# Per-tile hand-over of the expert buffers and a reordered Vector-engine schedule in the final FFN stage

A Trainium2 kernel in raw Bass, reviewed for correctness before it was run.

## The reference

~~~python
import numpy as np
import jax
import jax.numpy as jnp
def _softmax(x, axis=-1):
    return jax.nn.softmax(x, axis=axis)
def _gelu(x):
    return jax.nn.gelu(x, approximate=True)
def _silu(x):
    return jax.nn.silu(x)
def _sigmoid(x):
    return jax.nn.sigmoid(x)
def _layernorm(x, axis=-1, eps=1e-05):
    m = jnp.mean(x, axis=axis, keepdims=True)
    v = jnp.var(x, axis=axis, keepdims=True)
    return (x - m) / jnp.sqrt(v + eps)
def _scatter_add(tgt, idx, src, axis=0):
    return tgt.at[idx].add(src)
def _segment_sum(src, seg, n):
    return jax.ops.segment_sum(src, seg, n)
kernel_name = 'mk_macaron_d1_jaxref_r4_12f82f'
def setup_inputs(seed: int=0):
    np.random.seed(seed)
    _w = jnp.asarray
    def _L0_attn_setup():
        import jax, jax.numpy as jnp
        import numpy as np
        import math
        B, T, E, H = (4, 512, 256, 16)
        D = E // H
        rng = jax.random.key(seed)
        k1, k2, k3, k4, k5 = jax.random.split(rng, 5)
        scale_w = 1.0 / math.sqrt(E)
        return {'query': jax.random.normal(k1, (B, T, E), jnp.float32), 'key': jax.random.normal(k2, (B, T, E), jnp.float32), 'value': jax.random.normal(k3, (B, T, E), jnp.float32), 'in_proj_weight': jax.random.normal(k4, (3 * E, E), jnp.float32) * scale_w, 'out_proj_weight': jax.random.normal(k5, (E, E), jnp.float32) * scale_w}
    _L0_attn_in = _L0_attn_setup()
    def _L0_ffn_setup():
        import jax, jax.numpy as jnp
        import numpy as np
        E = 8
        K = 2
        D = 256
        B, N = (4, 1024)
        DC = 128
        key = jax.random.key(seed)
        ks = jax.random.split(key, 6)
        x = jax.random.normal(ks[0], (B, N, D), jnp.float32)
        cond = jax.random.normal(ks[1], (B, N, DC), jnp.float32)
        mask = jnp.ones((B, N), jnp.float32)
        W_shared = jax.random.normal(ks[2], (D, D), jnp.float32) * 0.02
        W_expert = jax.random.normal(ks[3], (D, D), jnp.float32) * 0.02
        W_gate = jax.random.normal(ks[4], (D, E - 1), jnp.float32) * 0.02
        bias = jnp.zeros((D,), jnp.float32)
        return dict(x=x, cond=cond, mask=mask, W_shared=W_shared, W_expert=W_expert, W_gate=W_gate, bias=bias)
    _L0_ffn_in = _L0_ffn_setup()
    _d = {'L0_attn_query': _L0_attn_in['query'], 'L0_attn_key': _L0_attn_in['key'], 'L0_attn_value': _L0_attn_in['value'], 'L0_attn_in_proj_weight': _L0_attn_in['in_proj_weight'], 'L0_attn_out_proj_weight': _L0_attn_in['out_proj_weight'], 'L0_ffn_cond': _L0_ffn_in['cond'], 'L0_ffn_mask': _L0_ffn_in['mask'], 'L0_ffn_W_shared': _L0_ffn_in['W_shared'], 'L0_ffn_W_expert': _L0_ffn_in['W_expert'], 'L0_ffn_W_gate': _L0_ffn_in['W_gate'], 'L0_ffn_bias': _L0_ffn_in['bias']}
    _x0 = _d['L0_attn_query']
    _d['L0_attn_query'] = jax.random.normal(jax.random.fold_in(jax.random.key(seed), 1), (8, 1024, 256), dtype=_x0.dtype)
    del _x0
    return _d
def reference(L0_attn_query, L0_attn_key, L0_attn_value, L0_attn_in_proj_weight, L0_attn_out_proj_weight, L0_ffn_cond, L0_ffn_mask, L0_ffn_W_shared, L0_ffn_W_expert, L0_ffn_W_gate, L0_ffn_bias):
    def _L0_attn_ref(query, key, value, in_proj_weight, out_proj_weight):
        import jax, jax.numpy as jnp
        import numpy as np
        import math
        B, T, E, H = (4, 512, 256, 16)
        D = E // H
        b, t, e = query.shape
        qkv = jnp.einsum('bte,fe->btf', query, in_proj_weight).reshape(b, t, 3, H, D)
        q = jnp.transpose(qkv[:, :, 0], (0, 2, 1, 3))
        k = jnp.transpose(qkv[:, :, 1], (0, 2, 1, 3))
        v = jnp.transpose(qkv[:, :, 2], (0, 2, 1, 3))
        q = q / math.sqrt(D)
        scores = jnp.einsum('bhqd,bhkd->bhqk', q, k)
        pos = jnp.arange(t)
        causal = pos[:, None] >= pos[None, :]
        scores = jnp.where(causal[None, None], scores, jnp.float32(-jnp.inf))
        attn = jax.nn.softmax(scores, axis=-1)
        out = jnp.einsum('bhqk,bhkd->bhqd', attn, v)
        out = jnp.transpose(out, (0, 2, 1, 3)).reshape(b, t, e)
        out = jnp.einsum('bte,fe->btf', out, out_proj_weight)
        return out
    def _L0_ffn_ref(x, cond, mask, W_shared, W_expert, W_gate, bias):
        import jax, jax.numpy as jnp
        import numpy as np
        E = 8
        K = 2
        D = 256
        B, N = (4, 1024)
        DC = 128
        b, n, d = x.shape
        T = b * n
        xf = x.reshape(T, d)
        scores = jax.nn.softmax(xf @ W_gate, axis=-1)
        expert_weights, _ = jax.lax.top_k(scores, K)
        expert_weights = expert_weights / expert_weights.sum(-1, keepdims=True)
        expert_indices = (jnp.arange(T * K) % E).reshape(T, K)
        te = expert_indices.reshape(-1)
        w = expert_weights.reshape(-1)
        capacity = K * T // E
        order = jnp.argsort(te, stable=True)
        sorted_e = te[order]
        hist = jnp.bincount(te, length=E)
        starts = jnp.concatenate([jnp.zeros((1,), hist.dtype), jnp.cumsum(hist)[:-1]])
        pos = jnp.arange(T * K) - starts[sorted_e]
        valid = pos < capacity
        dest = jnp.where(valid, sorted_e * capacity + pos, E * capacity)
        tok = order // K
        gathered = jnp.zeros((E * capacity + 1, d), x.dtype).at[dest].set(xf[tok])
        gathered = gathered[:-1]
        y = gathered @ W_expert.T
        contrib = w[order][:, None] * y[jnp.minimum(dest, E * capacity - 1)]
        moe_out = jnp.zeros((T, d), x.dtype).at[tok].add(jnp.where(valid[:, None], contrib, 0.0))
        shared = xf @ W_shared.T
        out = (shared + moe_out + bias).reshape(b, n, d)
        return out
    x = L0_attn_query
    x = x + 0.5 * _L0_ffn_ref(_layernorm(x, axis=-1), L0_ffn_cond, L0_ffn_mask, L0_ffn_W_shared, L0_ffn_W_expert, L0_ffn_W_gate, L0_ffn_bias)
    x = x + _L0_attn_ref(_layernorm(x, axis=-1), L0_attn_key, L0_attn_value, L0_attn_in_proj_weight, L0_attn_out_proj_weight)
    x = x + 0.5 * _L0_ffn_ref(_layernorm(x, axis=-1), L0_ffn_cond, L0_ffn_mask, L0_ffn_W_shared, L0_ffn_W_expert, L0_ffn_W_gate, L0_ffn_bias)
    return x
_drawn_inputs = setup_inputs
def setup_inputs(seed=0):
    import zlib
    import numpy as np
    out = dict(_drawn_inputs(seed))
    spreads = {'L0_ffn_bias': (0.0, 0.1)}
    factors = {}
    for name, (base, spread) in spreads.items():
        noise = np.random.default_rng([zlib.crc32(name.encode()), seed]).standard_normal(out[name].shape)
        drawn = base * np.exp(spread * noise) if base else spread * noise
        out[name] = jnp.asarray(drawn.astype(out[name].dtype))
    for name, factor in factors.items():
        out[name] = (out[name] * factor).astype(out[name].dtype)
    return out
~~~

## The kernel before

This version passed the check below.

Parts that the change does not touch are left out, as marked.

~~~python
from contextlib import ExitStack
import concourse.bass as bass
from concourse import mybir
F32 = mybir.dt.float32
F32R = mybir.dt.float32r
BF16 = mybir.dt.bfloat16
ALU = mybir.AluOpType
ACT = mybir.ActivationFunctionType
AX = mybir.AxisListType
P = 128
B, T, E = 8, 1024, 256
H, D = 16, 16
NEXP = 7
EPS = 1e-5
CHUNK = 512
TPC = CHUNK // P
NCHUNK = B * T // CHUNK
KC = E // P
GH = 4
NG = B * H // GH
GPB = H // GH
KT = T // P
BANK = 512
YL = E + NEXP + 1
W_QK, W_V, W_SH, W_EX, W_OUT = 0, 2 * E, 3 * E, 4 * E, 4 * E + YL
WCOLS = W_OUT + E
SROWS = 4 * D
SROWS_M = SROWS + 2
NBUF = 3
AHEAD = 3
MASKED = -1.0e38
SLOTS = [
# ... lines 33 to 42 left out
NSLOT = len(SLOTS)
TILES = NSLOT * GH
DIAG = [[off for j, q0, n, off in s if q0 == j * P] for s in SLOTS]
DIAG_SLOTS = [s for s in range(NSLOT) if DIAG[s]]
LOW_DONE, HIGH_DONE = 4, 8
MAX_SLOTS = [
# ... lines 49 to 58 left out
EARLY = (B - 1) * H
SB = 3
M_BANK = 1
class Arena:
    def __init__(self, nc, ctx, hold=None):
        self.nc, self.ctx, self.hold = nc, ctx, hold
    def sb(self, name, shape, dt=F32):
        return self.ctx.enter_context(self.nc.sbuf_tensor(name, shape, dt))
    def sem(self, name):
        return self.ctx.enter_context(self.nc.semaphore(name))
# ... lines 69 to 75 left out
class Hold:
    COLS = 8
# ... lines 78 to 89 left out
GATE_LINKS = 10
# ... lines 91 to 140 left out
        for ch in range(KC):
            for t in range(TPC):
                if ch == 0:
                    pe.wait_ge(self.xn_ready, k * TPC + t + 1)
                last = pe.transpose(self.banks["T"][ch][:, t * P:(t + 1) * P],
                                    src[:, t, ch * P:(ch + 1) * P], ident[:])
            last.then_inc(self.t_ready, 1)
    def act_high(self, act, k):
        for ch in range(KC):
            act.wait_ge(self.t_ready, k * KC + ch + 1)
            act.copy(self.xh[:, ch, :], self.banks["T"][ch][:]).then_inc(self.xh_ready, 1)
    def dve_low(self, dve, k):
        for ch in range(KC):
            dve.wait_ge(self.xh_ready, k * KC + ch + 1)
            dve.tensor_tensor(self.xl[:, ch, :], self.banks["T"][ch][:], self.xh[:, ch, :].bitcast(F32),
                              ALU.subtract).then_inc(self.xl_ready, 1)
    def tile(self, t):
        cols = slice(t * P, (t + 1) * P)
        return [self.xh[:, ch, cols] for ch in range(KC)], [self.xl[:, ch, cols] for ch in range(KC)]
    def whole(self):
        return [self.xh[:, ch, :] for ch in range(KC)], [self.xl[:, ch, :] for ch in range(KC)]
class Experts:
    def __init__(self, ar, name, w, banks, ln):
        self.w, self.banks, self.ln = w, banks, ln
        sb, sem = (lambda n, s, d=F32: ar.sb(f"{name}_{n}", s, d)), (lambda n: ar.sem(f"{name}_{n}"))
        self.xb = sb("xb", [P, TPC, E])
        self.acc = sb("acc", [P, TPC, E])
        self.yl = sb("yl", [P, TPC, YL])
        self.lmax = sb("lmax", [P, TPC])
        self.dl = sb("dl", [P, TPC, NEXP])
        self.ex = sb("ex", [P, TPC, 8])
        self.top = sb("top", [P, TPC, 8])
        self.den = sb("den", [P, TPC])
        self.rden = sb("rden", [P, TPC])
        self.w2 = sb("w2", [P, TPC, 2])
        self.wsum = sb("wsum", [P, TPC])
        self.ffn_ready = sem("ffn_ready")
        self.yl_ready = sem("yl_ready")
        self.acc_ready = sem("acc_ready")
        self.xb_ready = sem("xb_ready")
        self.gate_chain = sem("gate_chain")
        self.ex_ready = sem("ex_ready")
        self.out_ready = sem("out_ready")
    def pe_tile(self, pe, k, t):
        n = k * TPC + t
        sh, ex = self.banks["F"][t % 2]
        if t == 0:
            pe.wait_ge(self.ln.xl_ready, k * KC + KC)
        if not (k is FIRST and t < 2):
            pe.wait_ge(self.yl_ready, n - 1)
            pe.wait_ge(self.acc_ready, n - 1)
        lh, ll = self.ln.tile(t)
        wh, wl = self.w
        cols = slice(W_EX, W_EX + YL)
        project(pe, ex[:, 0:YL], lh, ll, [wh[:, ch, cols] for ch in range(KC)], [wl[:, ch, cols] for ch in range(KC)])
        cols = slice(W_SH, W_SH + E)
        project(pe, sh[:, 0:E], lh, ll, [wh[:, ch, cols] for ch in range(KC)],
                [wl[:, ch, cols] for ch in range(KC)]).then_inc(self.ffn_ready, 1)
    def act_tile(self, act, k, t, first=False):
        act.wait_ge(self.ffn_ready, k * TPC + t + 1)
        if t == 0 and not first:
            act.wait_ge(self.out_ready, k * TPC)
        act.mul(self.yl[:, t, :], self.banks["F"][t % 2][1][:, 0:YL], 0.5).then_inc(self.yl_ready, 1)
    def dve_tile(self, dve, k, t):
        dve.wait_ge(self.ffn_ready, k * TPC + t + 1)
        dve.wait_ge(self.xb_ready, k * TPC + t + 1)
        dve.scalar_tensor_tensor(out=self.acc[:, t, :], in0=self.banks["F"][t % 2][0][:, 0:E], scalar=0.5,
                                 in1=self.xb[:, t, :], op0=ALU.mult, op1=ALU.add).then_inc(self.acc_ready, 1)
    def dve_logits(self, dve, k):
        ch = Chain(dve, self.gate_chain, k * GATE_LINKS)
        dve.wait_ge(self.yl_ready, k * TPC + TPC)
        logits = self.yl[:, :, E:E + NEXP]
        ch(dve.tensor_reduce(self.lmax[:], logits, AX.X, ALU.max))
        ch(dve.tensor_tensor(self.dl[:], logits, self.lmax[:].unsqueeze(2).to_broadcast([P, TPC, NEXP]), ALU.subtract))
    def dve_gate(self, dve, k):
        ch = Chain(dve, self.gate_chain, k * GATE_LINKS)
        ch.n = 2
        dve.wait_ge(self.ex_ready, k + 1)
        self.ln.hold.dve(dve, 2)
        for t in range(TPC):
            last = dve.max(self.top[:, t, :], self.ex[:, t, :])
            if t < TPC - 1:
                last.then_inc(self.gate_chain, 1)
                ch.n += 1
        ch(last)
        ch(dve.tensor_tensor(self.den[:], self.top[:, :, 0], self.top[:, :, 1], ALU.add))
        ch(dve.reciprocal(self.rden[:], self.den[:]))
        ch(dve.tensor_tensor(self.w2[:], self.top[:, :, 0:2], self.rden[:].unsqueeze(2).to_broadcast([P, TPC, 2]), ALU.mult))
        ch(dve.tensor_tensor(self.wsum[:], self.w2[:, :, 0], self.w2[:, :, 1], ALU.add))
        assert ch.n == GATE_LINKS
    def act_exp(self, act, k):
        act.wait_ge(self.gate_chain, k * GATE_LINKS + 2)
        act.activation(self.ex[:, :, 0:NEXP], self.dl[:], ACT.Exp, scale=2.0).then_inc(self.ex_ready, 1)
    def dve_out(self, dve, k, t, out):
        if t == 0:
            dve.wait_ge(self.acc_ready, k * TPC + TPC)
        dve.scalar_tensor_tensor(out=out[:, t, :], in0=self.yl[:, t, 0:E], scalar=self.wsum[:, t:t + 1],
                                 in1=self.acc[:, t, :], op0=ALU.mult, op1=ALU.add).then_inc(self.out_ready, 1)
    def pool_xb(self, pool, k, x, hbias, first=False):
        if not first:
            pool.wait_ge(self.acc_ready, k * TPC)
        for t in range(TPC):
            pool.tensor_tensor(self.xb[:, t, :], x[:, t, :], hbias[:], ALU.add).then_inc(self.xb_ready, 1)
class _First(int):
    pass
FIRST = _First(0)
def stage_a(nc, psum, const, io, scratch):
    ident, mhalf, zero, hbias, wh, wl, hold = const
    with ExitStack() as ctx:
        ar = Arena(nc, ctx, hold)
        banks = {"T": psum[0:2], "F": [psum[2:4], psum[4:6]], "Q": psum[6:8]}
        x = ar.sb("a_x", [P, TPC, E])
        x1 = ar.sb("a_x1", [P, TPC, E])
        qk = ar.sb("a_qk", [P, 2 * KC, 2, CHUNK], F32R)
        v = ar.sb("a_v", [P, TPC, E])
        stage = ar.sb("a_stage", [P, KC, WCOLS])
        brow = ar.sb("a_brow", [P, E])
        ln1 = Ffn(ar, "a_ln1", (wh, wl), banks, zero)
        ln2 = Ffn(ar, "a_ln2", (wh, wl), banks, zero, 1)
        ffn = Experts(ar, "a_ffn", (wh, wl), banks, ln1)
        w_loaded = ar.sem("w_loaded")
        pad_ready = ar.sem("pad_ready")
        w_ready = ar.sem("w_ready")
        b_ready = ar.sem("b_ready")
        c_ready = ar.sem("c_ready")
        x_loaded = ar.sem("x_loaded")
        x1_stored = ar.sem("x1_stored")
        qk_stored = ar.sem("qk_stored")
        v_stored = ar.sem("v_stored")
        qkv_ready = ar.sem("qkv_ready")
        qh_ready = ar.sem("qh_ready")
        ql_ready = ar.sem("ql_ready")
        NQK, QKV = 2 * KC, 2 * KC + TPC // 2
        PROJ = [("qk", 0), ("qk", 1), ("v", 0), ("v", 1), ("qk", 2), ("qk", 3)]
        PROJ_EARLY = 3
        proj_bank = [*banks["F"][0], *banks["F"][1], *banks["Q"]]
        block = ctx.enter_context(nc.Block())
        @block.sync
        def _(sp):
            for src, col in io["weights"]:
                n = src.shape[1]
                sp.dma_start(stage[:, :, col:col + n], src.rearrange("(k p) n -> p k n", p=P)).then_inc(w_loaded, 16)
            sp.dma_start(brow[:], io["bias"].rearrange("(a n) -> a n", a=1).to_broadcast([P, E])).then_inc(w_loaded, 16)
            def load(c):
                sp.dma_start(x[:], io["x"][bass.ds(c, 1)].rearrange("a p t e -> p (a t) e")).then_inc(x_loaded, 16)
            def store_x1(c):
                sp.wait_ge(ffn.out_ready, c * TPC + TPC)
                sp.dma_start(scratch["x1"][bass.ds(c, 1)].rearrange("a p t e -> p (a t) e"), x1[:]).then_inc(x1_stored, 16)
            def store_qkv(c):
                for j in range(NQK):
                    sp.wait_ge(ql_ready, c * NQK + j + 1)
                    dst = scratch["qk"][bass.ds(c // 2, 1), j // KC, :, (j % KC) * P:(j % KC + 1) * P, bass.ds(c % 2, 1)]
                    sp.dma_start(dst.rearrange("a q r f n -> r (a q) (f n)"), qk[:, j, :, :].bitcast(F32)).then_inc(qk_stored, 16)
                sp.wait_ge(qh_ready, c * QKV + QKV)
                sp.dma_start(scratch["v"][bass.ds(c, 1)].rearrange("a t p e -> p (a t) e"), v[:]).then_inc(v_stored, 16)
            def step(c, prev, nxt2):
                if nxt2:
                    sp.wait_ge(ln1.xn_ready, c * TPC + 2 * TPC)
                    sp.wait_ge(ffn.xb_ready, c * TPC + 2 * TPC)
                    load(c + 2)
                store_x1(c)
                if prev:
                    store_qkv(c - 1)
# ... lines 304 to 307 left out
            step(0, False, True)
            with sp.Fori(1, NCHUNK - 2) as c:
                step(c, True, True)
            step(NCHUNK - 2, True, False)
            step(NCHUNK - 1, True, False)
            store_qkv(NCHUNK - 1)
            sp.wait_ge(x1_stored, NCHUNK * 16)
            sp.wait_ge(qk_stored, NCHUNK * NQK * 16)
            sp.wait_ge(v_stored, NCHUNK * 16)
        @block.gpsimd
        def _(pool):
            pool.memset(ident[:], 0.0).then_inc(c_ready, 1)
            pool.memset(mhalf[:], -0.5).then_inc(c_ready, 1)
            pool.memset(zero[:], 0.0).then_inc(c_ready, 1)
            pool.memset(ffn.ex[:], 0.0).then_inc(c_ready, 1)
            pool.memset(stage[:, :, W_EX + E + NEXP:W_EX + YL], 0.0).then_inc(pad_ready, 1)
            pool.wait_ge(c_ready, 4)
            pool.affine_select(out=ident[:], in_=ident[:], compare_op=ALU.not_equal, fill=1.0, base=0,
                               pattern=[[-1, P]], channel_multiplier=1).then_inc(c_ready, 1)
            pool.wait_ge(x_loaded, 16)
            pool.wait_ge(b_ready, 1)
            ln1.pool_rstd(pool, 0, mhalf, first=True)
            ffn.pool_xb(pool, 0, x, hbias, first=True)
            def step(c, nxt):
                if nxt:
                    ln1.pool_rstd(pool, c + 1, mhalf)
                    ffn.pool_xb(pool, c + 1, x, hbias)
                ln2.pool_rstd(pool, c, mhalf, first=(c is FIRST))
            step(FIRST, True)
            with pool.Fori(1, NCHUNK - 1) as c:
                step(c, True)
            step(NCHUNK - 1, False)
        @block.scalar
        def _(act):
            act.preload_act_table(ACT.Exp)
            act.wait_ge(x_loaded, 16)
            ln1.act_normalise(act, 0, x, first=True)
            ln1.act_high(act, 0)
            def high(c, j, first):
                kind, i = PROJ[j]
                act.wait_ge(qkv_ready, c * QKV + j + 1)
                if kind == "v":
                    if not first:
                        act.wait_ge(v_stored, c * 16)
                    act.copy(v[:, 2 * i:2 * i + 2, :], proj_bank[j][:].rearrange("p (t e) -> p t e", t=2)).then_inc(qh_ready, 1)
                else:
                    if not first:
                        act.wait_ge(qk_stored, c * NQK * 16)
                    act.mul(qk[:, i, 0, :], proj_bank[j][:], 0.25 if i < KC else 1.0).then_inc(qh_ready, 1)
            def step(c, prev, nxt, prev_first=False):
                first = c is FIRST
                def norm2(*tiles):
                    if prev:
                        ln2.act_normalise(act, FIRST if prev_first else c - 1, x1, prev_first, tiles)
                def norm1(*tiles):
                    if nxt:
                        ln1.act_normalise(act, c + 1, x, False, tiles)
                norm2(0)
                ffn.act_tile(act, c, 0, first)
                norm2(1, 2)
                ffn.act_tile(act, c, 1)
                norm2(3)
                ffn.act_tile(act, c, 2)
                if prev:
                    ln2.act_high(act, c - 1)
                norm1(0)
                ffn.act_tile(act, c, 3)
                norm1(1)
                ffn.act_exp(act, c)
                norm1(2, 3)
                if prev:
                    for j in range(PROJ_EARLY):
                        high(c - 1, j, prev_first)
                if nxt:
                    ln1.act_high(act, c + 1)
                if prev:
                    for j in range(PROJ_EARLY, QKV):
                        high(c - 1, j, prev_first)
            step(FIRST, False, True)
            step(1, True, True, True)
            with act.Fori(2, NCHUNK - 1) as c:
                step(c, True, True)
            step(NCHUNK - 1, True, False)
            ln2.act_normalise(act, NCHUNK - 1, x1)
            ln2.act_high(act, NCHUNK - 1)
            for j in range(QKV):
                high(NCHUNK - 1, j, False)
        @block.vector
        def _(dve):
            dve.wait_ge(w_loaded, 16 * (len(io["weights"]) + 1))
            dve.wait_ge(pad_ready, 1)
            dve.tensor_scalar(hbias[:], brow[:], 0.5, None, ALU.mult).then_inc(b_ready, 1)
            dve.tensor_copy(wh[:], stage[:]).then_inc(w_ready, 1)
            dve.wait_ge(w_ready, 1)
            dve.tensor_tensor(wl[:], stage[:], wh[:].bitcast(F32), ALU.subtract).then_inc(w_ready, 1)
            def low(c, i):
                j = PROJ.index(("qk", i))
                dve.wait_ge(qh_ready, c * QKV + j + 1)
                dve.scalar_tensor_tensor(out=qk[:, i, 1, :], in0=proj_bank[j][:], scalar=0.25 if i < KC else 1.0,
                                         in1=qk[:, i, 0, :].bitcast(F32), op0=ALU.mult,
                                         op1=ALU.subtract).then_inc(ql_ready, 1)
            def step(c, prev, nxt):
                ffn.dve_tile(dve, c, 0)
                if nxt:
                    dve.wait_ge(x_loaded, c * 16 + 32)
                    for t in (0, 1):
                        ln1.dve_stats(dve, c + 1, t, x)
                ffn.dve_tile(dve, c, 1)
                if nxt:
                    for t in (2, 3):
                        ln1.dve_stats(dve, c + 1, t, x)
                    ln1.dve_aggregate(dve, c + 1)
                ffn.dve_tile(dve, c, 2)
                if prev:
                    ln2.dve_low(dve, c - 1)
                ffn.dve_tile(dve, c, 3)
                ffn.dve_logits(dve, c)
                ffn.dve_gate(dve, c)
                if prev:
                    low(c - 1, 0)
                    dve.wait_ge(x1_stored, c * 16)
                    dve.wait_ge(ln2.xn_ready, c * TPC)
                for t in range(TPC):
                    ffn.dve_out(dve, c, t, x1)
                    if t:
                        dve.wait_ge(ffn.out_ready, c * TPC + t)
                        ln2.dve_stats(dve, c, t - 1, x1)
                dve.wait_ge(ffn.out_ready, c * TPC + TPC)
                ln2.dve_stats(dve, c, TPC - 1, x1)
                ln2.dve_aggregate(dve, c, first=(c is FIRST))
                if prev:
                    low(c - 1, 1)
                if nxt:
                    ln1.dve_low(dve, c + 1)
                if prev:
                    low(c - 1, 2)
                    low(c - 1, 3)
            dve.wait_ge(x_loaded, 16)
            for t in range(TPC):
# ... lines 447 to 454 left out
            for i in range(NQK):
                low(NCHUNK - 1, i)
        @block.tensor
        def _(pe):
            def qkv(c, js, first=False, last=False):
                th, tl = ln2.whole()
                for j in js:
# ... lines 462 to 467 left out
                    elif j in (0, 2):
                        pe.wait_ge(ffn.yl_ready, c * TPC + TPC + 3 + j // 2)
                        pe.wait_ge(ffn.acc_ready, c * TPC + TPC + 3 + j // 2)
                    elif j == 4 and not first:
                        pe.wait_ge(ql_ready, c * NQK)
                    bank = proj_bank[j]
# ... lines 474 to 477 left out
                    else:
                        cols = slice(W_V, W_V + E)
                        for t in (2 * i, 2 * i + 1):
                            lh, ll = ln2.tile(t)
                            done = project(pe, bank[:, (t % 2) * E:(t % 2 + 1) * E], lh, ll,
                                           [wh[:, ch, cols] for ch in range(KC)], [wl[:, ch, cols] for ch in range(KC)])
                        done.then_inc(qkv_ready, 1)
            def step(c, prev, nxt, prev_first=False):
                if prev and not prev_first:
                    pe.wait_ge(ql_ready, c * NQK - 2 * NQK + 2)
                ffn.pe_tile(pe, c, 0)
                if prev and not prev_first:
                    pe.wait_ge(qh_ready, c * QKV - 2 * QKV + 4)
                ffn.pe_tile(pe, c, 1)
# ... lines 492 to 495 left out
                if prev:
                    qkv(c - 1, range(PROJ_EARLY), prev_first)
                if nxt:
                    ln1.pe_transpose(pe, c + 1, ident)
                if prev:
                    qkv(c - 1, range(PROJ_EARLY, QKV), prev_first)
            pe.wait_ge(c_ready, 5)
            pe.wait_ge(w_ready, 2)
# ... lines 504 to 511 left out
def stage_b(nc, psum, const, scratch):
    ident, _, zero, *_, hold = const
    with ExitStack() as ctx:
# ... lines 515 to 551 left out
        STACK = 16 * 8
        ND = len(DIAG_SLOTS)
        class Group:
# ... lines 555 to 565 left out
            def first(self):
                return isinstance(self.r, int) and self.k == 0
        def groups(eng, step):
            step(Group(0, 0), False)
# ... lines 570 to 627 left out
        def _(pool):
# ... lines 629 to 644 left out
            def step(g, last):
                for s in DIAG_SLOTS:
# ... lines 647 to 652 left out
                    ins.then_inc(p_masked, 1)
                    if s == LOW_DONE and not last:
                        expand_v(g.next(1))
            expand_v(Group(0, 0))
            groups(pool, step)
        @block.scalar
        def _(act):
# ... lines 660 to 670 left out
            def exp(g, s):
                if not (g.first and s < NBUF):
                    act.wait_ge(pv_done, g.at(NSLOT, s - NBUF + 1))
                for h in range(GH):
# ... lines 675 to 677 left out
            def step(g, last):
                for s in range(NSLOT):
                    exp(g, s)
                    if s == 2 and not g.first:
                        out_o(g.next(-1), 1)
                    if s == NSLOT - AHEAD and not last:
                        out_m(g.next(1))
                    if s == LOW_DONE + 3:
# ... lines 686 to 694 left out
        def _(dve):
# ... lines 696 to 698 left out
            def maxima(g, a):
                for h in range(GH):
                    t = a * GH + h
                    dve.wait_ge(m_tile, g.at(TILES, t + 1))
                    if not (g.first and t < SB):
                        dve.wait_ge(m_read, g.at(TILES, t - SB + 1))
                    hold.dve(dve, t % 4)
# ... lines 706 to 742 left out
        def _(pe):
# ... lines 744 to 748 left out
            def max_tile(g, a, h):
                t = a * GH + h
                if t == 0:
                    pe.wait_ge(stacked[g.buf], g.turn(STACK, STACK))
                if not (g.first and t < SB):
                    pe.wait_ge(m_read, g.at(TILES, t - SB + 1))
                if t == GH and not g.first:
                    pe.wait_ge(m_out, g.at(1))
                for i, k0, n, off in MAX_SLOTS[a]:
# ... lines 758 to 760 left out
            def score_tile(g, s, h):
                t = s * GH + h
                if t == 0:
                    pe.wait_ge(m_placed[g.buf], g.turn(16, 16))
                if not (g.first and t < SB):
                    pe.wait_ge(p_ready, g.at(TILES, t - SB + 1))
                for j, q0, n, off in SLOTS[s]:
# ... lines 768 to 770 left out
            def values(g, s):
# ... lines 772 to 774 left out
                if s == 0:
                    pe.wait_ge(vx_ready, g.at(1, 1))
                if s < 2 and not g.first:
                    pe.wait_ge(o_out, g.at(2, s - 1))
                for j, q0, n, off in SLOTS[s]:
                    half, col = q0 // BANK, q0 % BANK
                    for h in range(GH):
                        last = pe.matmul(o_bank[half][2 * D * h:2 * D * (h + 1), col:col + n], vx[g.buf][:, j, h, :],
                                         probs[:, s % NBUF, h, off:off + n], start=(j == 0),
                                         stop=(s in (LOW_DONE, HIGH_DONE) and half == (s == HIGH_DONE)),
                                         tile_position=(0, 2 * D * h))
                last.then_inc(pv_done, 1)
            def step(g, last):
                for s in range(NSLOT):
                    for h in range(GH):
                        score_tile(g, s, h)
                        if not last:
# ... lines 792 to 794 left out
                            else:
                                max_tile(g.next(2), a - NSLOT, h)
                    if s == NSLOT - AHEAD and not last:
                        turn_m(g.next(1))
                    if s >= 2:
# ... lines 800 to 815 left out
def stage_c(nc, psum, const, io, scratch):
    ident, mhalf, zero, hbias, wh, wl, hold = const
    with ExitStack() as ctx:
# ... lines 819 to 844 left out
        LOADS = 16 * 2 * KC
        block = ctx.enter_context(nc.Block())
        @block.sync
        def _(sp):
# ... lines 849 to 858 left out
            def store(c):
                sp.wait_ge(ffn.out_ready, c * TPC + TPC)
                sp.dma_start(io["out"][bass.ds(c, 1)].rearrange("a p t e -> p (a t) e"), out[:]).then_inc(stored, 16)
            def step(c, prev2, nxt, nxt2):
                if nxt2:
                    sp.wait_ge(on_ready, c * KC + 2 * KC)
                    load_o(c + 2)
                if nxt:
                    sp.wait_ge(x2_ready, c * TPC + TPC)
                    load_x1(c + 1)
                if prev2:
                    store(c - 2)
            load_o(0)
            load_x1(0)
            sp.dma_start(den[:], scratch["o_rows"][EARLY:B * H, D].rearrange("h f (q n) -> h (f q) n", n=T * H // P)).then_inc(den_loaded, 16)
            sp.wait_ge(on_ready, KC)
            load_o(1)
            step(0, False, True, True)
            sp.wait_ge(r_ready, 1)
            sp.dma_start(scratch["r"][EARLY:B * H, :].rearrange("h (q n) -> (h q) n", n=T * H // P), den[:]).then_inc(r_stored, 16)
            sp.wait_ge(r_stored, 16)
            step(1, False, True, True)
            with sp.Fori(2, NCHUNK - 2) as c:
                step(c, True, True, True)
            step(NCHUNK - 2, True, True, False)
            step(NCHUNK - 1, True, False, False)
            store(NCHUNK - 2)
            store(NCHUNK - 1)
            sp.wait_ge(stored, NCHUNK * 16)
        @block.gpsimd
        def _(pool):
            pool.memset(ffn.ex[:], 0.0).then_inc(c_ready, 1)
            def divide(c, first=False):
                pool.wait_ge(o_loaded, c * LOADS + LOADS)
                if not first:
                    pool.wait_ge(ol_ready, c * KC)
                for ch in range(KC):
                    pool.tensor_tensor(on[:, ch, :], num[:, ch, :], rden[:, ch, :], ALU.mult).then_inc(on_ready, 1)
            def step(c, nxt, first=False):
                if nxt:
                    divide(c + 1)
                ln.pool_rstd(pool, c, mhalf, first)
                ffn.pool_xb(pool, c, x2, hbias, first)
            divide(0, True)
            step(0, True, True)
            with pool.Fori(1, NCHUNK - 1) as c:
                step(c, True)
            step(NCHUNK - 1, False)
        @block.scalar
        def _(act):
            act.wait_ge(c_ready, 1)
            def high(c, first=False):
                if not first:
                    act.wait_ge(op_ready, c * TPC)
                for ch in range(KC):
                    act.wait_ge(on_ready, c * KC + ch + 1)
                    act.copy(oh[:, ch, :], on[:, ch, :]).then_inc(oh_ready, 1)
            def step(c, prev, here, nxt, prev_first=False):
                k = FIRST if prev_first else c - 1
                def normalise(*tiles):
                    if here:
                        ln.act_normalise(act, c, x2, not prev, tiles)
                if prev:
                    ln.act_high(act, k)
                if nxt:
                    high(c + 1)
                if prev:
                    ffn.act_tile(act, k, 0, prev_first)
                    ffn.act_tile(act, k, 1)
                normalise(0)
                if prev:
                    ffn.act_tile(act, k, 2)
                normalise(1, 2)
                if prev:
                    ffn.act_tile(act, k, 3)
                normalise(3)
                if prev:
                    ffn.act_exp(act, k)
            high(0, True)
            step(0, False, True, True)
            step(1, True, True, True, True)
            with act.Fori(2, NCHUNK - 1) as c:
                step(c, True, True, True)
            step(NCHUNK - 1, True, True, False)
            step(NCHUNK, True, False, False)
        @block.vector
        def _(dve):
            def low(c, ch):
                dve.wait_ge(oh_ready, c * KC + ch + 1)
                dve.tensor_tensor(ol[:, ch, :], on[:, ch, :], oh[:, ch, :].bitcast(F32),
                                  ALU.subtract).then_inc(ol_ready, 1)
            def output(c, t):
                if t == 0:
                    if not (isinstance(c, int) and c == 0):
                        dve.wait_ge(stored, c * 16)
                ffn.dve_out(dve, c, t, out)
            def step(c, prev2, prev, here, nxt):
                if here:
                    dve.wait_ge(x1_loaded, c * 16 + 16)
                    if prev:
                        dve.wait_ge(ln.xn_ready, c * TPC)
                        dve.wait_ge(ffn.xb_ready, c * TPC)
                for t in range(TPC):
                    if here:
                        dve.wait_ge(op_ready, c * TPC + t + 1)
                        dve.tensor_tensor(x2[:, t, :], o_bank[t % 2][:, (t // 2) * E:(t // 2 + 1) * E], x1[:, t, :],
                                          ALU.add).then_inc(x2_ready, 1)
                    if prev2:
                        output(c - 2, t)
                    if here:
                        dve.wait_ge(x2_ready, c * TPC + t + 1)
                        ln.dve_stats(dve, c, t, x2)
                    if prev and t == 1:
                        ln.dve_low(dve, c - 1)
                if here:
                    ln.dve_aggregate(dve, c, not prev)
                if prev:
                    ffn.dve_tile(dve, c - 1, 0)
                if nxt:
                    low(c + 1, 0)
                if prev:
                    ffn.dve_tile(dve, c - 1, 1)
                if nxt:
                    low(c + 1, 1)
                if prev:
                    ffn.dve_tile(dve, c - 1, 2)
                    ffn.dve_tile(dve, c - 1, 3)
                    ffn.dve_logits(dve, c - 1)
                    ffn.dve_gate(dve, c - 1)
            for ch in range(KC):
                low(0, ch)
            step(0, False, False, True, True)
            dve.wait_ge(den_loaded, 16)
            dve.reciprocal(den[:], den[:]).then_inc(r_ready, 1)
            step(1, False, True, True, True)
            step(2, True, True, True, True)
            with dve.Fori(3, NCHUNK - 1) as c:
                step(c, True, True, True, True)
            step(NCHUNK - 1, True, True, True, False)
            step(NCHUNK, True, True, False, False)
            for t in range(TPC):
                output(NCHUNK - 1, t)
        @block.tensor
        def _(pe):
            def project_out(c, later, tiles):
                if tiles[0] == 0:
                    pe.wait_ge(ol_ready, c * KC + KC)
                    if later:
                        pe.wait_ge(x2_ready, c * TPC)
                cols = slice(W_OUT, W_OUT + E)
                for t in tiles:
                    if t >= 2:
                        pe.wait_ge(x2_ready, c * TPC + t - 1)
                    toks = slice(t * P, (t + 1) * P)
                    project(pe, o_bank[t % 2][:, (t // 2) * E:(t // 2 + 1) * E],
                            [oh[:, ch, toks] for ch in range(KC)], [ol[:, ch, toks] for ch in range(KC)],
                            [wh[:, ch, cols] for ch in range(KC)],
                            [wl[:, ch, cols] for ch in range(KC)]).then_inc(op_ready, 1)
            def step(c, prev, here=True, prev_first=False):
                k = FIRST if prev_first else c - 1
                if here:
                    project_out(c, prev, [0])
                if prev:
                    ln.pe_transpose(pe, k, ident)
                if here:
                    project_out(c, prev, range(1, TPC))
                if prev:
                    for t in range(TPC):
                        ffn.pe_tile(pe, k, t)
            step(0, False)
            step(1, True, prev_first=True)
            with pe.Fori(2, NCHUNK) as c:
                step(c, True)
            step(NCHUNK, True, here=False)
def macaron(nc, x, wqkv_t, wsh_t, wex_t, wgate, wout_t, bias, out):
    scr_qk = nc.dram_tensor("scr_qk", [B, 2, 2, E, T // CHUNK, CHUNK], F32).ap()
    scr_v = nc.dram_tensor("scr_v", [NCHUNK, TPC, P, E], F32).ap()
    scr_x1 = nc.dram_tensor("scr_x1", [NCHUNK, P, TPC, E], F32).ap()
    scr_o = nc.dram_tensor("scr_o", [NG, P, 2, CHUNK], F32).ap()
    scr_r = nc.dram_tensor("scr_r", [B * H, T], F32).ap()
    scratch = {
        "qk": scr_qk,
        "qk_b": scr_qk.rearrange("b k q (g h d) f n -> b k q g h d (f n)", g=GPB, h=GH),
        "v": scr_v,
        "v_b": scr_v.rearrange("(b f) t p (g n) -> b (f t) p g n", f=2, g=GPB),
        "x1": scr_x1,
        "o": scr_o,
        "o_rows": scr_o.rearrange("g (h r) f n -> (g h) r f n", h=GH),
        "r": scr_r,
    }
    io = {
        "x": x.rearrange("(c t p) e -> c p t e", t=TPC, p=P),
        "out": out.rearrange("(c t p) e -> c p t e", t=TPC, p=P),
        "weights": [(wqkv_t, W_QK), (wsh_t, W_SH), (wex_t, W_EX), (wgate, W_EX + E), (wout_t, W_OUT)],
        "bias": bias,
    }
    with ExitStack() as ctx:
        ar = Arena(nc, ctx)
        psum = [ctx.enter_context(nc.psum_tensor(f"bank{n}", [P, BANK], F32)) for n in range(8)]
        ident = ar.sb("ident", [P, P])
        mhalf = ar.sb("mhalf", [P, TPC])
        zero = ar.sb("zero", [P, TPC])
# ... lines 1061 to 1067 left out
def kernel(**inputs):
# ... lines 1069 to 1083 left out
    args = [nc.dram_tensor(n, a.shape, mybir.dt.from_np(a.dtype), kind="ExternalInput").ap() for n, a in arrays.items()]
    out = nc.dram_tensor("out", [B * T, E], F32, kind="ExternalOutput").ap()
# ... lines 1086 to 1089 left out
~~~

## The change

The change relaxes two chunk-wide waits in `Experts` to tile-wide ones. Scalar may refill `yl[:, t, :]` once that tile's previous output is formed, and GpSimd may refill `xb[:, t, :]` once that tile's previous sum is taken. In stage C the Vector engine defers the gate of chunk c-2 into step c, behind the first `x2` add, so that it does not stall on the Exp at the end of a step. The outputs of chunk c-2 are then interleaved tile by tile with `dve_tile` of chunk c-1, and one extra step drains the last chunk.

~~~diff
--- before.py
+++ after.py
@@ -197,10 +197,10 @@
         project(pe, sh[:, 0:E], lh, ll, [wh[:, ch, cols] for ch in range(KC)],
                 [wl[:, ch, cols] for ch in range(KC)]).then_inc(self.ffn_ready, 1)
     def act_tile(self, act, k, t, first=False):
         act.wait_ge(self.ffn_ready, k * TPC + t + 1)
-        if t == 0 and not first:
-            act.wait_ge(self.out_ready, k * TPC)
+        if not first:
+            act.wait_ge(self.out_ready, k * TPC - TPC + t + 1)
         act.mul(self.yl[:, t, :], self.banks["F"][t % 2][1][:, 0:YL], 0.5).then_inc(self.yl_ready, 1)
     def dve_tile(self, dve, k, t):
         dve.wait_ge(self.ffn_ready, k * TPC + t + 1)
         dve.wait_ge(self.xb_ready, k * TPC + t + 1)
@@ -236,11 +236,11 @@
             dve.wait_ge(self.acc_ready, k * TPC + TPC)
         dve.scalar_tensor_tensor(out=out[:, t, :], in0=self.yl[:, t, 0:E], scalar=self.wsum[:, t:t + 1],
                                  in1=self.acc[:, t, :], op0=ALU.mult, op1=ALU.add).then_inc(self.out_ready, 1)
     def pool_xb(self, pool, k, x, hbias, first=False):
-        if not first:
-            pool.wait_ge(self.acc_ready, k * TPC)
         for t in range(TPC):
+            if not first:
+                pool.wait_ge(self.acc_ready, k * TPC - TPC + t + 1)
             pool.tensor_tensor(self.xb[:, t, :], x[:, t, :], hbias[:], ALU.add).then_inc(self.xb_ready, 1)
 class _First(int):
     pass
 FIRST = _First(0)
@@ -364,15 +364,15 @@
                         ln1.act_normalise(act, c + 1, x, False, tiles)
                 norm2(0)
                 ffn.act_tile(act, c, 0, first)
                 norm2(1, 2)
-                ffn.act_tile(act, c, 1)
+                ffn.act_tile(act, c, 1, first)
                 norm2(3)
-                ffn.act_tile(act, c, 2)
+                ffn.act_tile(act, c, 2, first)
                 if prev:
                     ln2.act_high(act, c - 1)
                 norm1(0)
-                ffn.act_tile(act, c, 3)
+                ffn.act_tile(act, c, 3, first)
                 norm1(1)
                 ffn.act_exp(act, c)
                 norm1(2, 3)
                 if prev:
@@ -923,15 +923,15 @@
                 if nxt:
                     high(c + 1)
                 if prev:
                     ffn.act_tile(act, k, 0, prev_first)
-                    ffn.act_tile(act, k, 1)
+                    ffn.act_tile(act, k, 1, prev_first)
                 normalise(0)
                 if prev:
-                    ffn.act_tile(act, k, 2)
+                    ffn.act_tile(act, k, 2, prev_first)
                 normalise(1, 2)
                 if prev:
-                    ffn.act_tile(act, k, 3)
+                    ffn.act_tile(act, k, 3, prev_first)
                 normalise(3)
                 if prev:
                     ffn.act_exp(act, k)
             high(0, True)
@@ -962,30 +962,26 @@
                     if here:
                         dve.wait_ge(op_ready, c * TPC + t + 1)
                         dve.tensor_tensor(x2[:, t, :], o_bank[t % 2][:, (t // 2) * E:(t // 2 + 1) * E], x1[:, t, :],
                                           ALU.add).then_inc(x2_ready, 1)
-                    if prev2:
-                        output(c - 2, t)
+                    if prev2 and t == 0:
+                        ffn.dve_gate(dve, c - 2)
                     if here:
                         dve.wait_ge(x2_ready, c * TPC + t + 1)
                         ln.dve_stats(dve, c, t, x2)
                     if prev and t == 1:
                         ln.dve_low(dve, c - 1)
                 if here:
                     ln.dve_aggregate(dve, c, not prev)
-                if prev:
-                    ffn.dve_tile(dve, c - 1, 0)
-                if nxt:
-                    low(c + 1, 0)
-                if prev:
-                    ffn.dve_tile(dve, c - 1, 1)
-                if nxt:
-                    low(c + 1, 1)
-                if prev:
-                    ffn.dve_tile(dve, c - 1, 2)
-                    ffn.dve_tile(dve, c - 1, 3)
+                for t in range(TPC):
+                    if prev2:
+                        output(c - 2, t)
+                    if prev:
+                        ffn.dve_tile(dve, c - 1, t)
+                    if nxt and t < KC:
+                        low(c + 1, t)
+                if prev:
                     ffn.dve_logits(dve, c - 1)
-                    ffn.dve_gate(dve, c - 1)
             for ch in range(KC):
                 low(0, ch)
             step(0, False, False, True, True)
             dve.wait_ge(den_loaded, 16)
@@ -995,10 +991,9 @@
             with dve.Fori(3, NCHUNK - 1) as c:
                 step(c, True, True, True, True)
             step(NCHUNK - 1, True, True, True, False)
             step(NCHUNK, True, True, False, False)
-            for t in range(TPC):
-                output(NCHUNK - 1, t)
+            step(NCHUNK + 1, True, False, False, False)
         @block.tensor
         def _(pe):
             def project_out(c, later, tiles):
                 if tiles[0] == 0:
~~~

## The check

The check is the build for the chip, then a run in the instruction-level simulator with its race detector on. The run must end, and the outputs must be finite and agree with the reference within bounds. The ways it can end:

A. it passes
B. a data race: two accesses to the same memory (SBUF, PSUM or DRAM) that nothing orders, a PSUM bank conflict among them
C. a semaphore race: a wait that different increments can meet, or an increment or clear that is not ordered with a wait and can change what the wait sees
D. deadlock or hang: instructions wait on each other for ever, whether the build finds the cycle, the simulator stops, or the run times out
E. NaN or inf turns up in an output or on the way
F. wrong values: finite, but they differ from the reference by more than the check allows
G. a read of memory that was never written or still holds another tile's data, or an access out of bounds
H. the build refuses the kernel: no space, an operand or instruction that the hardware rules do not allow, or a check of the builder such as low-precision accumulation
I. the chip stops the program with an error

## The review, before the run

**`yl` (written by Scalar, read by Vector).** `act_tile(k, t)` now waits for `out_ready >= k * TPC - TPC + t + 1`. For k=1, t=0..3 that is 1..4, exactly the completion of `dve_out(0, t)`.
- The other reader is `dve_logits(k-1)`, which reads column block `E:E+NEXP` of all four tiles. It finishes before `dve_gate(k-1)` and so before the first `dve_out(k-1, 0)`, through the chain and `ex_ready`.
- Chunk 0 skips the wait on all four tiles, because `first` or `prev_first` is now passed to each call. Without that, the values 0*4-4+t+1 would be -3..0.

**`xb` (written by GpSimd, read by Vector).** Tile t waits for `acc_ready >= (k-1)*4+t+1`, the increment of the `dve_tile(k-1, t)` that read the old contents. Writers of `x` and `x2` still wait for full `xb_ready` counts before overwriting. Safe.

**`gate_chain`.** The Vector order is now logits(k), gate(k), logits(k+1), with gate(k) one step later.
- The counts run 10k+2, 10k+10, 10k+12, so `ch.n = 2` still matches.
- `act_exp(k)` waits for 10k+2, which implies gate(k-1) has finished reading `ex`.
- `dl` is rewritten only after gate(k-1) waited on `ex_ready`.

**`wsum`.** gate(c-2) rewrites it in step c, and `dve_out(c-3, 3)` read it in step c-1. logits(c-2) in between waits for `yl_ready` of `act_tile(c-2, 3)`, which waited for that output. Ordered.

**Deadlock, stage C, step c.**
- gate(c-2) needs exp(c-2), the last item of Scalar step c-1. That needs logits(c-2), the outputs of c-3 and the normalise of c-1, all served by Vector step c-1 or earlier.
- The second loop runs `output(c-2,t)`, `dve_tile(c-1,t)`, `low(c+1,t)`. `low` needs Scalar `high(c+1)`, which precedes `act_tile(c-1,0)` in Scalar's order. `high` needs `op_ready` for all of chunk c, which the first loop lets PE produce.
- `pe_tile(c-1,2)` needs `act_tile(c-1,0)`, which needs only `output(c-2,0)`. Under the old chunk-wide wait this interleaving would have locked; with the tile-wide wait it advances.
- `output(c-2,0)` waits for `stored >= (c-2)*16`. `store(c-3)` is at the end of SP step c-1 and depends on Vector step c-1 only.
- GpSimd `divide(c+1)` needs `low(c)` from step c-1. No cycle.

In stage A both waits only become weaker, and Vector issues in the same order as before.

**Tails.** gate(0) and output(0) fall in `step(2, ...)`, where c-2 is the integer 0, so the `stored` wait is skipped. `step(NCHUNK, ...)` does logits of the last chunk. `step(NCHUNK + 1, True, False, False, False)` does its gate and four outputs. `out_ready` ends at NCHUNK*TPC, as the final store expects.

**`acc`, the least trusted place.** `output(c-2, t)` reads `acc[:, t, :]`, and the next Vector compute instruction, `dve_tile(c-1, t)`, overwrites it.
- Its waits are `ffn_ready` and `xb_ready`. Through `pe_tile` they reach back only to tile t-2's output, so no semaphore orders this pair; Vector program order does.
- Before the change, `x2_ready` and other waits fell between the two.
- This is a write after a read on one in-order engine. The Trainium skill's VectorE page says the next op does not start until the pipe empties, and the hazard it measures is read-after-write. The old read has therefore consumed its data before the write lands. A detector that demands a semaphore even here would report it.
- The opposite direction, `dve_out` reading a fresh `acc`, keeps its `acc_ready` wait.

**PSUM.** F banks are still freed by `yl_ready` and `acc_ready`. `o_bank` and T bank traffic is unchanged.

**Numerics, shapes, builder.** No operand changed. The new wait values are affine in the loop variable, like those already used.

Chances: A 73%, B 15%, C 1%, D 6%, E 1%, F 2%, G 1%, H 1%, I 0%.

Forecast: A

## The result

The version failed with a data race.

~~~text
RaceCondition: Single-core race (core 0)
WRITE(c_ffn_acc) without proper synchronization with prior op READ(c_ffn_acc) which is DVE instruction #4631, but this WRITE is only synchronized with DVE instructions through #4625.
Prior Instruction I-8604 : DVE TensorScalarPtr wait:S[c_ffn_acc_ready]>=4 out=[dt.float32@c_out_set:[[1024, 128], [1, 256]]] in=[dt.float32@c_ffn_yl_set:[[1056, 128], [1, 256]], dt.float32@c_ffn_wsum_set:[[4, 128], [1, 1]], dt.float32@c_ffn_acc_set:[[1024, 128], [1, 256]]] op0=AluOpType.mult reverse0=False op1=AluOpType.add reverse1=False apply_transpose=False is_tensor_scalar_addr=False is_scalar_tensor_tensor=True is_tensor_tensor_scan=False negate_second_output=False  update:S[c_ffn_out_ready]++1
Current Instruction I-8607 : DVE TensorScalarPtr wait:S[c_ffn_xb_ready]>=5 out=[dt.float32@c_ffn_acc_set:[[1024, 128], [1, 256]]] in=[dt.float32@bank2_set:[[512, 128], [1, 256]], 0.5, dt.float32@c_ffn_xb_set:[[1024, 128], [1, 256]]] op0=AluOpType.mult reverse0=False op1=AluOpType.add reverse1=False apply_transpose=False is_tensor_scalar_addr=False is_scalar_tensor_tensor=True is_tensor_tensor_scan=False negate_second_output=False  update:S[c_ffn_acc_ready]++1
~~~

## The repair

A later version passed the same check. Against the failing version:

~~~diff
--- before.py
+++ after.py
@@ -966,22 +966,26 @@
                     if prev2 and t == 0:
                         ffn.dve_gate(dve, c - 2)
                     if here:
                         dve.wait_ge(x2_ready, c * TPC + t + 1)
                         ln.dve_stats(dve, c, t, x2)
                     if prev and t == 1:
                         ln.dve_low(dve, c - 1)
                 if here:
                     ln.dve_aggregate(dve, c, not prev)
+                if prev2:
+                    output(c - 2, 0)
                 for t in range(TPC):
-                    if prev2:
-                        output(c - 2, t)
+                    if prev2 and t + 1 < TPC:
+                        output(c - 2, t + 1)
                     if prev:
+                        if prev2:
+                            dve.wait_ge(ffn.out_ready, c * TPC - 2 * TPC + t + 1)
                         ffn.dve_tile(dve, c - 1, t)
                     if nxt and t < KC:
                         low(c + 1, t)
                 if prev:
                     ffn.dve_logits(dve, c - 1)
             for ch in range(KC):
                 low(0, ch)
             step(0, False, False, True, True)
             dve.wait_ge(den_loaded, 16)
~~~

## Why

**The pair.** The tool's two instructions can be placed by their wait values.
- The prior READ waits for `c_ffn_acc_ready` >= 4. In `dve_out` that is `k * TPC + TPC` with k = 0 and t = 0, so it is `output(0, 0)`.
- The WRITE waits for `c_ffn_xb_ready` >= 5. In `dve_tile` that is `k * TPC + t + 1` with k = 1 and t = 0, so it is `dve_tile(1, 0)`.

Both come from `step(2, True, True, True, True)` on Vector, where the new loop has `output(c - 2, t)` followed directly by `ffn.dve_tile(dve, c - 1, t)`. The first reads `acc[:, 0, :]` and the second overwrites it.

**Why nothing orders them.** The detector does not count issue order between these two Vector instructions. It says the WRITE is synchronised only through DVE #4625, while the READ is #4631. No wait in front of the WRITE reaches the READ:
- `ffn_ready` >= 5 comes from `pe_tile(1, 0)`. That waits for `xl_ready` >= 4, `yl_ready` >= 3 and `acc_ready` >= 3. The newest Vector work among these is `ln.dve_low(dve, c - 1)`, in the first loop. The earlier `project_out(2, ...)` on PE waits for `x2_ready` up to 10, also first-loop work.
- `xb_ready` >= 5 comes from `pool_xb(1, ...)`, which waits for `acc_ready` >= 1, the `dve_tile` of chunk 0.
- `acc_ready` >= 4, on the READ itself, names `dve_tile(0, 3)` of the step before.

`output(0, 0)` signals only `out_ready`. Scalar waits for that in `act_tile(1, 0)`, and the result first returns to Vector at `dve_tile(1, 2)`, through `yl_ready` >= 5 and `pe_tile(1, 2)`, which also waits for `acc_ready` >= 5 from `dve_tile(1, 0)`. The chain reaches back two tiles, so by the same arithmetic tiles 1 to 3 have the same gap. The tool stopped at the first.

**Why the old order passed.** Outputs ran in the first loop. After `output(0, t)` for t = 0 to 2, Vector issued the next `x2` add and waited for its `x2_ready`, a later Vector completion that covers the output. For tile 3, the old `act_tile(1, 0)` waited for `out_ready` >= 4, which `dve_tile(1, 3)` inherited through `pe_tile(1, 3)` and its `yl_ready` >= 6.

**The repair.** The curing line is `dve.wait_ge(ffn.out_ready, c * TPC - 2 * TPC + t + 1)` before `dve_tile`. At c = 2, t = 0 it waits for 1, the completion of `output(0, 0)`. The values run 1 to 4 over that step and rise by 4 with each c. This is a real ordering, because the increment sits on the reading instruction.

The guard `if prev2:` skips the wait where no output precedes. Hoisting `output(c - 2, 0)` and issuing `output(c - 2, t + 1)` ahead puts at least one other Vector compute instruction between each tile's output and its wait; for the last tile it is `dve_tile(c - 1, 2)`. For this race that supplies no ordering; it bears on how long the wait stalls. The wait alone, in the unhoisted loop, should also cure the race (not run).

The tile-wide waits in `act_tile` and `pool_xb`, the `first` flags and the moved `dve_gate` are untouched by the repair.

**Not settled.** The evidence does not show which instruction #4625 is, since the bodies of `dve_stats` and `dve_aggregate` are left out.

## On a chip

Harm on the chip is not shown. The Trainium skill's VectorE page measures stale data only for a read after a write on the same engine, and it does say that a following instruction that is not held starts before the earlier one has finished; every operand of the two instructions covers 128 partitions and so starts in the same quadrant, so its rule gives no reason for a hold between them. Whether the later write could overtake the earlier stream's reads is not measured there, so this rests on an open point, and the run shows only the checker's objection.

## The review in hindsight

The review found the exact pair, called it the least trusted place, and worked out correctly that the `pe_tile` path reaches "only to tile t-2's output, so no semaphore orders this pair". It even wrote that "A detector that demands a semaphore even here would report it", gave B 15%, and chose A.

The step that went wrong is "Vector program order does". Having named the detector's possible objection, the review still rested its forecast on issue order on one engine satisfying the race detector, which nothing in the printed code showed. It leaned on the skill's sentence about the pipe emptying, but the same passage ends by saying that an instruction that is not held starts earlier.

The review was also uneven. For `wsum`, another write after a read on Vector, it looked for and found a semaphore path through `yl_ready` before writing "Ordered". The same standard applied to `acc` fails.

The code gave the hint. Stage A follows its outputs with `dve.wait_ge(ffn.out_ready, c * TPC + TPC)` before any later `dve_tile`, and `w_ready` puts a semaphore between two dependent Vector instructions, as the calls to `Chain` appear to do (its body is left out). The wait on `w_ready` and the one in stage A serve reads after writes, so for a write after a read this is a hint and no more. The review's own remark that waits used to fall between the two instructions named what the reorder had removed.

## What to carry to other kernels

When a change brings two compute instructions of one engine next to each other, list every buffer that the first reads and the second writes, and find a completed wait or an explicit drain that covers the first; the run above shows that the detector does not accept issue order for a write after a read on Vector. Waits that were put there for another purpose may have been ordering the pair, so ask which of them the reorder moves away. When a chunk-wide wait becomes tile-wide, recount how far back each indirect path reaches: here it reached tile t-2 where tile t was needed.
